# A change to a kernel

A Trainium2 kernel in Tile. Each change is traced through the code before it is run; then its result is given, and at the end why.

## The inputs

The reference program's inputs, by name, type and shape:

~~~text
L0_attn_x: float32 [2, 1024, 512]
L0_attn_w_kv: float32 [512, 128]
L0_attn_b_kv: float32 [128]
L0_attn_w_ku: float32 [128, 256]
L0_attn_b_ku: float32 [256]
L0_attn_w_kr: float32 [512, 256]
L0_attn_b_kr: float32 [256]
L0_attn_w_vu: float32 [128, 512]
L0_attn_b_vu: float32 [512]
L0_attn_w_q: float32 [512, 128]
L0_attn_b_q: float32 [128]
L0_attn_w_qu: float32 [128, 256]
L0_attn_b_qu: float32 [256]
L0_attn_w_qr: float32 [128, 256]
L0_attn_b_qr: float32 [256]
L0_attn_w_o: float32 [512, 512]
L0_attn_b_o: float32 [512]
L0_ffn_W_syn: float32 [2048, 512]
L0_ffn_b_syn: float32 [2048]
L0_ffn_W_out: float32 [512, 2048]
L0_ffn_b_out: float32 [512]
L0_ffn_gamma: float32 [512]
L0_ffn_beta: float32 [512]
~~~

## The kernel

This version passes the check below. Parts that the changes do not touch are left out, as marked.

~~~python
import math
from contextlib import ExitStack
import concourse.bass as bass
import concourse.tile as tile
from concourse import mybir
from concourse.masks import make_identity
from concourse._compat import with_exitstack
F8 = mybir.dt.float8e4
F16 = mybir.dt.float16
BF16 = mybir.dt.bfloat16
F32 = mybir.dt.float32
I32 = mybir.dt.int32
I8 = mybir.dt.int8
AF = mybir.ActivationFunctionType
ALU = mybir.AluOpType
AX = mybir.AxisListType
PSUM = bass.MemoryType.PSUM
DRAM = bass.MemoryType.DRAM
P = 128
B, S, D = 2, 1024, 512
NT = B * S
NTILE = NT // P
NF = 2048
DC = D // P
FC = NF // P
HD = 32
NH = 16
TG = 512
EPS = 1e-5
USC = 1024.0
KTOP = 204
MID = 2 * 199.5 - NF
LAST = 2 * 203 - NF
PASSES = 5
GMAX = 4
NEG = -1e30
NSLAB = 14
NS2 = 14
GROUPS1 = (4, 4, 4, 4)
GROUPS2 = (4, 4, 4, 4)
class Res:
    def __init__(self, n):
        self.free = [0.0] * n
class Phase:
    def __init__(self, older, **sub):
        self.older = older
        self.sub = {k: {c: [cap, 0, n] for c, (cap, n) in v.items()} for k, v in sub.items()}
    def need(self, kind):
        return sum(min(cap, held + left) - held for cap, held, left in self.sub.get(kind, {}).values())
class Thread:
    def __init__(self, gen, prio, now):
        self.gen, self.prio, self.ready = gen, prio, now
        self.done = None
        self.pend = None
class Sched:
    LAT = {"PE": 150, "ACT": 150, "DVE": 120, "POOL": 150, "XT": 2100, "DMA": 2000}
    def __init__(self, pools):
        self.t = {k: 0.0 for k in self.LAT}
        self.live = []
        self.now = 0.0
        self.pools = pools
    def spawn(self, gen, prio):
        th = Thread(gen, prio, self.now)
        self.live.append(th)
        self.advance(th)
        return th
    def granted(self, pend):
        _, kind, ph, c = pend
        free = self.pools[kind].free
        if not free:
            return None
        if ph is not None:
            cap, held, _ = ph.sub[kind][c]
            if held >= cap or len(free) - 1 < sum(o.need(kind) for o in ph.older):
                return None
        return min(free)
    def advance(self, th):
        while True:
            try:
                th.pend = next(th.gen)
            except StopIteration:
                th.done = th.ready
                self.live.remove(th)
                return
            kind = th.pend[0]
            if kind == "rel":
                _, pool, ph, c = th.pend
                self.pools[pool].free.append(th.ready)
                if ph is not None:
                    ph.sub[pool][c][1] -= 1
            elif kind == "wait" and all(e.done is not None for e in th.pend[1]):
                th.ready = max([th.ready] + [e.done for e in th.pend[1]])
            else:
                return
    def run(self):
        while self.live:
            best = None
            for th in self.live:
                kind = th.pend[0]
                if kind == "wait":
                    if any(e.done is None for e in th.pend[1]):
                        continue
                    est = max([th.ready] + [e.done for e in th.pend[1]])
                elif kind == "acq":
                    at = self.granted(th.pend)
                    if at is None:
                        continue
                    est = max(th.ready, at)
                elif kind == "ANY":
                    _, k = min((max(th.ready, self.t[a[0]]) + a[1], n) for n, a in enumerate(th.pend[1]))
                    alt = th.pend[1][k]
                    est = max(th.ready, self.t[alt[0]])
                else:
                    est = max(th.ready, self.t[kind])
                key = (est, th.prio)
                if best is None or key < best[0]:
                    best = (key, th, alt if kind == "ANY" else None)
            assert best is not None, [(t.pend[:2], t.prio) for t in self.live]
            (est, _), th, alt = best
            if alt is not None:
                th.pend = alt
            kind = th.pend[0]
            if kind == "wait":
                th.ready = est
            elif kind == "acq":
                _, pool, ph, c = th.pend
                free = self.pools[pool].free
                free.remove(min(free))
                if ph is not None:
                    ph.sub[pool][c][1] += 1
                    ph.sub[pool][c][2] -= 1
                th.ready = est
            else:
                self.now = max(self.now, est)
                cost = th.pend[1]
                th.pend[2]()
                self.t[kind] = est + cost
                th.ready = est + cost + self.LAT[kind]
            self.advance(th)
def once(eng, cost, fn):
    yield (eng, cost, fn)
class Kernel:
    def __init__(self, ctx, tc, io):
        self.nc, self.tc, self.io = tc.nc, tc, io
        self.const = ctx.enter_context(tc.tile_pool(name="const", bufs=1))
        self.slabs = ctx.enter_context(tc.tile_pool(name="slabs", bufs=NSLAB))
        self.s2s = ctx.enter_context(tc.tile_pool(name="s2s", bufs=NS2))
        self.sm = ctx.enter_context(tc.tile_pool(name="sm", bufs=3))
        self.b2s = ctx.enter_context(tc.tile_pool(name="b2s", bufs=3, space=PSUM))
        self.b1s = ctx.enter_context(tc.tile_pool(name="b1s", bufs=2, space=PSUM))
        self.dram = ctx.enter_context(tc.tile_pool(name="dram", bufs=1, space=DRAM))
    def sched(self):
        s = Sched({"slab": Res(NSLAB), "s2": Res(NS2), "b2": Res(3), "b1": Res(2), "junk": Res(1), "st": Res(1)})
        self.sc = s
        return s
    def c(self, shape, name, dt=F32):
        return self.const.tile(shape, dt, tag=name, name=name)
    def s(self, shape, tag, dt=F32):
        return self.sm.tile(shape, dt, tag=tag, name=tag)
    def slab(self, name):
        return self.slabs.tile([P, NF], F32, tag="slab", name=name)
    def s2(self, name):
        return self.s2s.tile([P, D], F32, tag="s2", name=name)
    def b2(self, name):
        return self.b2s.tile([P, 2, 512], F32, tag="b2", name=name)
    def b1(self, name):
        return self.b1s.tile([P, 512], F32, tag="b1", name=name)
    def rsqrt(self, out, v, n, tag):
        nc = self.nc
        y = self.s([P, n], tag + "y")
        a = self.s([P, n], tag + "a")
        nc.gpsimd.tensor_tensor(y, v, self.mhalf[:, 0:n], op=ALU.pow)
        nc.gpsimd.tensor_tensor(a, y, y, op=ALU.mult)
        nc.gpsimd.tensor_tensor(a, a, v, op=ALU.mult)
        nc.gpsimd.tensor_scalar(a, a, -0.5, 1.5, op0=ALU.mult, op1=ALU.add)
        nc.gpsimd.tensor_tensor(out, y, a, op=ALU.mult)
    def copy(self, out, in_, n):
        nc = self.nc
        return ("ANY", (("DVE", 80 + 0.58 * n, lambda: nc.vector.tensor_copy(out, in_)),
                        ("POOL", 100 + 0.87 * n, lambda: nc.gpsimd.tensor_scalar(out, in_, 1.0, 0.0, op0=ALU.mult, op1=ALU.add)),
                        ("ACT", 210 + 0.84 * n, lambda: nc.scalar.activation(out, in_, AF.Copy))))
    def evac(self, out, in_, n):
        nc = self.nc
        return ("ANY", (("DVE", 80 + 1.05 * n, lambda: nc.vector.tensor_copy(out, in_)),
                        ("ACT", 200 + 0.83 * n, lambda: nc.scalar.activation(out, in_, AF.Copy))))
    def tt(self, out, a, b, op, n):
        nc = self.nc
        return ("ANY", (("DVE", 80 + 1.08 * n, lambda: nc.vector.tensor_tensor(out, a, b, op=op)),
                        ("POOL", 110 + 2.0 * n, lambda: nc.gpsimd.tensor_tensor(out, a, b, op=op))))
    def affine(self, out, in_, add, mul, n):
        nc = self.nc
        return ("ANY", (("DVE", 80 + 0.58 * n, lambda: nc.vector.tensor_scalar(out, in_, add, mul, op0=ALU.add, op1=ALU.mult)),
                        ("POOL", 120 + 1.2 * n, lambda: nc.gpsimd.tensor_scalar(out, in_, add, mul, op0=ALU.add, op1=ALU.mult))))
    def biased(self, out, in_, bs):
        nc = self.nc
        return ("ANY", (("ACT", 720, lambda: nc.scalar.activation(out, in_, AF.Identity, bias=bs)),
                        ("DVE", 620, lambda: nc.vector.tensor_scalar(out, in_, bs, None, op0=ALU.add))))
    def stats(self, x, o):
        b6 = self.s([P, 6], "b6")
        self.nc.vector.bn_stats(b6, x)
        self.nc.vector.bn_aggr(o, b6)
    def constants(self):
        nc = self.nc
        self.mhalf = self.c([P, 8], "mhalf")
        nc.gpsimd.memset(self.mhalf, -0.5)
        self.ones = self.c([P, P], "ones")
        nc.vector.memset(self.ones, 1.0)
        self.t1 = self.c([P, FC, DC, P], "t1", F8)
        self.t2 = self.c([P, DC, FC, P], "t2", F8)
        self.bg = self.c([P, NF], "bg")
        self.iota = self.c([P, GMAX, 8], "iota")
        for j in range(8):
            nc.vector.memset(self.iota[:, :, j], float(NF - 2 * KTOP + 2 + 2 * j))
        self.flag = self.c([P, GMAX], "flag")
        nc.gpsimd.memset(self.flag, 0.0)
        self.b1k = self.c([P, D], "b1k")
        self.gam = self.c([P, D], "gam")
        self.bet = self.c([P, D], "bet")
        self.junk = self.c([P, NF], "junk", I8)
        self.part = self.c([P, 2, 4], "part")
        self.nz = self.c([P, 4], "nz")
        self.hp = self.c([P, 2], "hp")
        self.hn = self.c([P, 2], "hn")
        self.sums = self.c([P, 2], "sums")
    def total(self, ps, part, o):
        nc = self.nc
        nc.tensor.matmul(ps[:, 0:4], self.ones, part, start=True, stop=True)
        nc.vector.tensor_reduce(o, ps[:, 0:4], axis=AX.X, op=ALU.add)
    def chunk(self, ph, ws, wi, q, load, prio):
        nc = self.nc
        yield ("acq", "slab", ph, "w")
        w = ws[q] = self.slab("w")
        yield ("DMA", 5300, lambda: load(w))
        pt = self.part[:, wi, q : q + 1]
        if q % 2 == 0:
            yield ("ACT", 2000, lambda: nc.scalar.activation(self.junk, w, AF.Abs, accum_out=pt))
        else:
            yield ("DVE", 2250, lambda: nc.vector.tensor_reduce(pt, w, axis=AX.X, op=ALU.add, apply_absolute_value=True))
    def thresholds(self, ph, wi, chunks):
        nc = self.nc
        yield ("wait", chunks)
        yield ("acq", "b1", None, None)
        ps = self.b1("ptot")
        s = self.sums[:, wi : wi + 1]
        hp, hn = self.hp[:, wi : wi + 1], self.hn[:, wi : wi + 1]
        yield ("PE", 300, lambda: nc.tensor.matmul(ps[:, 0:4], self.ones, self.part[:, wi, :], start=True, stop=True))
        def f():
            nc.vector.tensor_reduce(s, ps[:, 0:4], axis=AX.X, op=ALU.add)
            nc.vector.tensor_scalar(s, s, 1.0 / (D * NF), None, op0=ALU.mult)
            nc.vector.tensor_scalar(hp, s, 1e-8, 0.5, op0=ALU.add, op1=ALU.mult)
            nc.vector.tensor_scalar(hn, hp, -1.0, None, op0=ALU.mult)
        yield ("DVE", 700, f)
        yield ("rel", "b1", None, None)
    def ternary(self, ph, ws, wi, q, thr, pool):
        nc = self.nc
# ... lines 256 to 261 left out
        if pool:
            yield ("POOL", 4900, lambda: nc.gpsimd.tensor_scalar(a, w, hn, 0.0, op0=ALU.is_lt, op1=ALU.add))
            yield ("POOL", 4900, lambda: nc.gpsimd.tensor_scalar(t, w, hp, 0.0, op0=ALU.is_gt, op1=ALU.add))
            yield ("POOL", 3700, lambda: nc.gpsimd.tensor_tensor(t, t, a, op=ALU.subtract))
        else:
            yield ("DVE", 1250, lambda: nc.vector.tensor_scalar(a, w, hn, None, op0=ALU.is_lt))
            yield ("DVE", 2280, lambda: nc.vector.scalar_tensor_tensor(t, w, hp, a, op0=ALU.is_gt, op1=ALU.subtract))
        yield ("rel", "slab", ph, "w")
        if wi == 0:
            nz = self.nz[:, q : q + 1]
            self.nzt.append(self.sc.spawn(once("ACT", 2000, lambda: nc.scalar.activation(self.junk, t, AF.Abs, accum_out=nz)), -8))
        yield ("XT", 2200, lambda: nc.sync.dma_start_transpose(a.rearrange("p (a n) -> p a n", n=P), t))
        dst = self.t1[:, 4 * q : 4 * q + 4].rearrange("p a c n -> p (a c n)") if wi == 0 else self.t2[:, q].rearrange("p c n -> p (c n)")
# ... lines 275 to 277 left out
            yield ("DVE", 1250, lambda: nc.vector.tensor_copy(dst, a, saturate=False))
# ... lines 279 to 282 left out
        nc, sc, io = self.nc, self.sc, self.io
# ... lines 284 to 296 left out
    def scales(self, thr, bld):
# ... lines 298 to 301 left out
        Z = self.Z = self.c([P, 1], "Z")
# ... lines 303 to 306 left out
        mg = self.c([P, 1], "mg")
        one = self.c([P, GMAX], "one")
        self.init = self.c([P, 3, 2, GMAX], "init")
        tt = self.c([P, 3], "tt")
        yield ("wait", [bld])
        def bstats():
            for i in range(4):
                nc.vector.bn_stats(bst[:, i, :], self.bg[:, i * 512 : (i + 1) * 512])
            nc.vector.bn_aggr(bmv, bst.rearrange("p a b -> p (a b)"))
            nc.vector.tensor_reduce(Z, self.bg, axis=AX.X, op=ALU.max, apply_absolute_value=True)
        yield ("DVE", 4800, bstats)
        yield ("wait", [thr])
        def first():
            nc.vector.scalar_tensor_tensor(Z, s1, float(D) * 1.001, Z, op0=ALU.mult, op1=ALU.add)
            nc.vector.tensor_scalar(Z, Z, 1.0 / 32768.0, 1e-33, op0=ALU.mult, op1=ALU.max)
            nc.vector.reciprocal(g, Z)
            nc.vector.tensor_scalar(self.a1, s1, g, 1.0 / USC, op0=ALU.mult, op1=ALU.mult)
            nc.vector.tensor_scalar(self.bg, self.bg, g, None, op0=ALU.mult)
        yield ("DVE", 2200, first)
        yield ("wait", self.t1r)
        yield ("acq", "b1", None, None)
        ps = self.b1("pnz")
        yield ("PE", 300, lambda: nc.tensor.matmul(ps[:, 0:4], self.ones, self.nz, start=True, stop=True))
        def second():
            nc.vector.tensor_reduce(var, ps[:, 0:4], axis=AX.X, op=ALU.add)
            nc.vector.tensor_scalar(var, var, s1, 1.0 / NF, op0=ALU.mult, op1=ALU.mult)
            nc.vector.scalar_tensor_tensor(var, var, s1, bmv[:, 1:2], op0=ALU.mult, op1=ALU.add)
            nc.vector.tensor_scalar(var, var, 1e-30, None, op0=ALU.max)
        yield ("DVE", 800, second)
        yield ("rel", "b1", None, None)
        yield ("POOL", 2400, lambda: self.rsqrt(sg, var, 1, "rs1"))
        def third():
            nc.vector.tensor_scalar(sg, sg, var, g, op0=ALU.mult, op1=ALU.mult)
            nc.vector.tensor_scalar(mg, bmv[:, 0:1], g, -1.0, op0=ALU.mult, op1=ALU.mult)
            nc.vector.memset(one, 1.0)
            for i, (m, sv) in enumerate(((0.9, MID + 648.0), (-0.9, MID - 648.0), (0.0, 0.0))):
                nc.vector.memset(self.init[:, i, 1, :], sv)
                nc.vector.scalar_tensor_tensor(tt[:, i : i + 1], sg, m - 1.296, mg, op0=ALU.mult, op1=ALU.add)
                nc.vector.tensor_scalar(self.init[:, i, 0, :], one, tt[:, i : i + 1], None, op0=ALU.mult)
        yield ("DVE", 1500, third)
    def outs(self, thr2):
        nc, io = self.nc, self.io
        self.k2 = self.c([P, 1], "k2")
        for dst, name in ((self.b1k, "b_out"), (self.gam, "gamma"), (self.bet, "beta")):
            yield ("DMA", 700, lambda: nc.scalar.dma_start(dst, io[name].partition_broadcast(P)))
        yield ("POOL", 600, lambda: nc.gpsimd.tensor_scalar(self.b1k, self.b1k, USC, 0.0, op0=ALU.mult, op1=ALU.add))
        yield ("POOL", 600, lambda: nc.gpsimd.tensor_scalar(self.gam, self.gam, 0.5, 0.0, op0=ALU.mult, op1=ALU.add))
        yield ("POOL", 600, lambda: nc.gpsimd.tensor_scalar(self.bet, self.bet, 0.5, 0.0, op0=ALU.mult, op1=ALU.add))
        yield ("wait", [thr2, self.scale_r])
        yield ("DVE", 100, lambda: nc.vector.tensor_scalar(self.k2, self.sums[:, 1:2], self.Z, USC, op0=ALU.mult, op1=ALU.mult))
    def ffn_phase(self, older):
        n = NTILE
        return Phase(older, slab={"z": (8, n), "y": (1, n), "h": (2, n), "T": (2, n)},
                     s2={"x": (4, n), "u": (1, n), "uh": (2, n), "uT": (2, n), "v": (4, n), "r": (1, n)})
    def start_ffn(self, ph, groups, src, dst, src_ready, prio, exact=False):
        out, g0 = [], 0
        rdy = self.dst_ready = [None] * NTILE
        for n in groups:
            out.append(self.sc.spawn(self.group(ph, src, dst, src_ready, rdy, g0, n, prio + g0, exact), prio + g0))
            g0 += n
        return out
    def group(self, ph, src, dst, src_ready, rdy, g0, G, prio, exact):
        nc, sc = self.nc, self.sc
        xs = [None] * G
        mv = self.s([P, G, 2], "mv")
        rk = self.s([P, G], "rk")
        nm = self.s([P, G], "nm")
        def load(j):
            yield ("wait", src_ready(g0 + j))
            yield ("acq", "s2", ph, "x")
            x = xs[j] = self.s2("x")
            yield ("DMA", 700, lambda: nc.sync.dma_start(x, src(g0 + j)))
            yield ("DVE", 700, lambda: self.stats(x, mv[:, j, :]))
        ld = [sc.spawn(load(j), prio + 0.1 * j) for j in range(G)]
        yield ("wait", ld)
        def scales():
            ve = self.s([P, G], "ve")
            nc.gpsimd.tensor_scalar(ve, mv[:, :, 1], 1.0, EPS, op0=ALU.mult, op1=ALU.add)
            self.rsqrt(rk, ve, G, "rsl")
            nc.gpsimd.tensor_scalar(rk, rk, USC, 0.0, op0=ALU.mult, op1=ALU.add)
            nc.gpsimd.tensor_scalar(nm, mv[:, :, 0], -1.0, 0.0, op0=ALU.mult, op1=ALU.add)
        yield ("POOL", 2800, scales)
        zs = [None] * G
        fr = [sc.spawn(self.front(ph, xs, zs, nm, rk, j), prio + 0.1 * j) for j in range(G)]
        th = self.s([P, G], "th")
        vs = [None] * G
        mo = self.s([P, G, 2], "mo")
        if exact:
            for j in range(G):
                yield ("wait", [fr[j]])
                yield ("acq", "slab", ph, "y")
                y = self.slab("ye")
                yield ("DVE", 120000, lambda: self.exact(zs[j], y, th[:, j : j + 1]))
                yield ("rel", "slab", ph, "y")
        else:
            yield from self.search(ph, zs, fr, th, G, prio)
        tl = [sc.spawn(self.tail(ph, src, g0 + j, zs, vs, th, nm, rk, mo, j), prio - 20 + 0.1 * j) for j in range(G)]
        yield ("wait", tl)
        ro = self.s([P, G], "ro")
        nb = self.s([P, G], "nb")
        def oscales():
            vo = self.s([P, G], "vo")
            nc.gpsimd.tensor_scalar(vo, mo[:, :, 1], 1.0, EPS * USC * USC, op0=ALU.mult, op1=ALU.add)
            self.rsqrt(ro, vo, G, "rso")
            nc.gpsimd.tensor_tensor(nb, mo[:, :, 0], ro, op=ALU.mult)
            nc.gpsimd.tensor_scalar(nb, nb, -1.0, 0.0, op0=ALU.mult, op1=ALU.add)
        yield ("POOL", 2800, oscales)
        fin = [sc.spawn(self.final(ph, src, dst, g0 + j, vs[j], nb[:, j : j + 1], ro[:, j : j + 1]), prio - 20 + 0.1 * j) for j in range(G)]
        for j in range(G):
            rdy[g0 + j] = fin[j]
    def exact(self, z, y, th):
        nc = self.nc
        m = self.s([P, 8], "em")
        nc.vector.max(m, z)
        src = z
        for r in range(KTOP // 8):
            nc.vector.match_replace(y, m, src, NEG)
            nc.vector.max(m, y)
            src = y
        nc.vector.tensor_scalar(th, m[:, (KTOP - 1) % 8 : (KTOP - 1) % 8 + 1], 0.0, None, op0=ALU.max)
    def search(self, ph, zs, fr, th, G, prio):
        nc = self.nc
        st = self.s([P, 3, 2, G], "stt")
        lo, hi, tc_ = st[:, 0], st[:, 1], st[:, 2]
        yield ("wait", [self.scale_r])
        yield ("DVE", 100, lambda: nc.vector.tensor_copy(st, self.init[:, :, :, 0:G]))
        sv = tc_[:, 1, :]
        def sign(j):
            nc.scalar.activation(self.junk, zs[j], AF.Sign, bias=tc_[:, 0, j : j + 1], accum_out=tc_[:, 1, j : j + 1])
        def bracket():
            mb = self.s([P, G], "mb", I32)
            mn = self.s([P, G], "mn", I32)
            nc.vector.tensor_scalar(mb, sv, MID, None, op0=ALU.is_gt)
            nc.vector.tensor_scalar(mn, sv, MID, None, op0=ALU.is_le)
            nc.vector.copy_predicated(lo, mb.unsqueeze(1).to_broadcast([P, 2, G]), tc_)
            nc.vector.copy_predicated(hi, mn.unsqueeze(1).to_broadcast([P, 2, G]), tc_)
        def update():
            bracket()
            d = self.s([P, 2, G], "d")
            nc.vector.tensor_tensor(d, hi, lo, op=ALU.subtract)
            r = self.s([P, G], "r")
            nc.vector.reciprocal(r, d[:, 1, :])
            w = self.s([P, G], "w")
            nc.vector.scalar_tensor_tensor(w, lo[:, 1, :], -MID, d[:, 0, :], op0=ALU.add, op1=ALU.mult)
            nc.vector.tensor_tensor(w, w, r, op=ALU.mult)
            nc.vector.tensor_tensor(tc_[:, 0, :], lo[:, 0, :], w, op=ALU.subtract)
        t = self.s([P, G], "t")
        def settle():
            bracket()
            mp = self.s([P, G], "mp", I32)
            nc.vector.tensor_scalar(mp, lo[:, 1, :], LAST + 0.25, None, op0=ALU.is_gt)
            nc.vector.copy_predicated(lo, mp.unsqueeze(1).to_broadcast([P, 2, G]), hi)
            nc.vector.tensor_scalar(t, lo[:, 0, :], -1.0, None, op0=ALU.mult)
# ... lines 460 to 466 left out
        for j in range(G):
            yield ("acq", "slab", ph, "y")
            y = self.slab("y")
            yield ("DVE", 2280, lambda: nc.vector.scalar_tensor_tensor(y, zs[j], t[:, j : j + 1], zs[j], op0=ALU.is_le, op1=ALU.mult))
            yield ("DVE", 2220, lambda: nc.vector.max(m8[:, j, :], y))
            yield ("rel", "slab", ph, "y")
        eq = self.s([P, G, 8], "eq")
        q = self.s([P, G], "q")
        def pick():
            nc.vector.tensor_tensor(eq, m8, t.unsqueeze(2).to_broadcast([P, G, 8]), op=ALU.is_equal)
            nc.vector.tensor_reduce(q, eq, axis=AX.X, op=ALU.add)
            nc.vector.tensor_tensor(q, q, lo[:, 1, :], op=ALU.subtract)
            oh = self.s([P, G, 8], "oh")
            nc.vector.tensor_tensor(oh, self.iota[:, 0:G], q.unsqueeze(2).to_broadcast([P, G, 8]), op=ALU.is_equal)
            nc.vector.tensor_tensor(oh, oh, m8, op=ALU.mult)
            nc.vector.tensor_reduce(th, oh, axis=AX.X, op=ALU.add)
            nc.vector.tensor_scalar(th, th, 0.0, None, op0=ALU.max)
        yield ("DVE", 1500, pick)
        def flags():
            fl = self.flag[:, 0:G]
            f = self.s([P, G], "f")
            nc.gpsimd.tensor_scalar(f, q, float(NF - 2 * KTOP + 1), 0.0, op0=ALU.is_lt, op1=ALU.add)
            nc.gpsimd.tensor_tensor(fl, fl, f, op=ALU.add)
            f = self.s([P, G], "f")
            nc.gpsimd.tensor_scalar(f, q, float(NF - 2 * KTOP + 17), 0.0, op0=ALU.is_gt, op1=ALU.add)
            nc.gpsimd.tensor_tensor(fl, fl, f, op=ALU.add)
            nc.gpsimd.tensor_tensor(fl, fl, eq[:, :, 7], op=ALU.add)
# ... lines 494 to 522 left out
            def mm():
                for c in range(DC):
                    for k in range(2):
                        for n in range(2):
                            q = 2 * h + n
                            nc.tensor.matmul(zp[:, n, :], uT[:, k, c, :], self.t1[:, 4 * q : 4 * q + 4, c, :],
                                             start=(c == 0 and k == 0), stop=(c == DC - 1 and k == 1))
# ... lines 530 to 533 left out
            yield ("DVE", 1200, lambda: nc.vector.scalar_tensor_tensor(
                z[:, hs], zp.rearrange("p a b -> p (a b)"), self.a1, self.bg[:, hs], op0=ALU.mult, op1=ALU.add))
            yield ("rel", "b2", None, None)
    def tail(self, ph, src, i, zs, vs, th, nm, rk, mo, j):
        nc, sc = self.nc, self.sc
        z = zs[j]
        yield ("DVE", 2280, lambda: nc.vector.scalar_tensor_tensor(z, z, th[:, j : j + 1], z, op0=ALU.is_ge, op1=ALU.mult))
# ... lines 541 to 563 left out
            def mm():
                for c in range(FC):
                    nc.tensor.matmul(po, hT[:, k, c, :], self.t2[:, :, c, :], start=(k == 0 and c == 0), stop=(k == 1 and c == FC - 1))
            yield ("PE", 3500, mm)
        yield ("rel", "slab", ph, "T")
        yield ("DVE", 660, lambda: nc.vector.scalar_tensor_tensor(v, po, self.k2, v, op0=ALU.mult, op1=ALU.add))
        yield ("rel", "b1", None, None)
        yield ("DVE", 700, lambda: self.stats(v, mo[:, j, :]))
    def final(self, ph, src, dst, i, v, nb, ro):
        nc = self.nc
        yield ("acq", "s2", ph, "r")
        r = self.s2("r")
        yield ("DMA", 700, lambda: nc.sync.dma_start(r, src(i)))
        yield self.tt(r, r, self.bet, ALU.add, D)
        yield ("ANY", (("ACT", 700, lambda: nc.scalar.activation(v, v, AF.Identity, bias=nb, scale=ro)),
                       ("DVE", 380, lambda: nc.vector.tensor_scalar(v, v, ro, nb, op0=ALU.mult, op1=ALU.add)),
                       ("POOL", 560, lambda: nc.gpsimd.tensor_scalar(v, v, ro, nb, op0=ALU.mult, op1=ALU.add))))
        yield self.tt(v, v, self.gam, ALU.mult, D)
        yield self.tt(v, v, r, ALU.add, D)
        yield ("rel", "s2", ph, "r")
        yield ("DMA", 700, lambda: nc.sync.dma_start(dst(i), v))
        yield ("rel", "s2", ph, "v")
    def attn_constants(self):
        nc, io = self.nc, self.io
        self.wkv = self.c([P, DC, 128], "wkv")
        self.wkr = self.c([P, DC, 256], "wkr")
        self.wq = self.c([P, DC, 128], "wq")
        self.wku = self.c([P, 256], "wku")
        self.wqu = self.c([P, 2, 256], "wqu")
        self.wvu = self.c([P, D], "wvu")
        self.wo = self.c([P, 4, D], "wo")
        self.bvu = self.c([P, D], "bvu")
        self.bo = self.c([P, D], "bo")
        self.bcol = self.c([P, 10], "bcol")
        self.ident = self.c([P, P], "ident")
        self.identb = self.c([P, P], "identb", BF16)
        self.mask = self.c([P, P], "mask", BF16)
        self.maskT = self.c([P, P], "maskT", BF16)
        self.oner = self.c([3, TG], "oner", F16)
        self.kscr = [self.dram.tile([2, D, TG], F16, tag=f"kscr{t}", name=f"kscr{t}") for t in range(NT // TG)]
        self.qscr = [self.dram.tile([2, D, TG], F16, tag=f"qscr{t}", name=f"qscr{t}") for t in range(NT // TG)]
        make_identity(nc, self.ident)
        nc.vector.tensor_copy(self.identb, self.ident)
        nc.gpsimd.memset(self.mask, 0.0)
        nc.gpsimd.affine_select(out=self.mask, in_=self.mask, pattern=[[-1, P]], base=0, channel_multiplier=1, compare_op=ALU.is_ge, fill=NEG)
        nc.gpsimd.memset(self.maskT, 0.0)
        nc.gpsimd.affine_select(out=self.maskT, in_=self.maskT, pattern=[[1, P]], base=0, channel_multiplier=-1, compare_op=ALU.is_ge, fill=NEG)
        self.one16 = self.c([P, HD], "one16", F16)
        nc.vector.memset(self.one16, 1.0)
        nc.vector.memset(self.oner, 1.0)
    def load_attn(self):
        nc, io = self.nc, self.io
        def rows(t, a):
            return lambda: nc.sync.dma_start(t, io[a].rearrange("(c p) d -> p c d", p=P))
        def col(i, a, n):
            return lambda: nc.sync.dma_start(self.bcol[:, i : i + n], io[a].rearrange("(c p) -> p c", p=P))
        for cost, f in ((900, rows(self.wkv, "w_kv")), (1500, rows(self.wkr, "w_kr")), (900, rows(self.wq, "w_q")),
                        (2500, rows(self.wo, "w_o")),
                        (700, lambda: nc.sync.dma_start(self.wku, io["w_ku"])),
                        (700, lambda: nc.sync.dma_start(self.wqu[:, 0, :], io["w_qu"])),
                        (700, lambda: nc.sync.dma_start(self.wqu[:, 1, :], io["w_qr"])),
                        (900, lambda: nc.sync.dma_start(self.wvu, io["w_vu"])),
                        (700, col(0, "b_kv", 1)), (700, col(1, "b_q", 1)), (700, col(2, "b_ku", 2)), (700, col(4, "b_kr", 2)),
                        (700, col(6, "b_qu", 2)), (700, col(8, "b_qr", 2)),
                        (700, lambda: nc.sync.dma_start(self.bvu, io["b_vu"].partition_broadcast(P))),
                        (700, lambda: nc.sync.dma_start(self.bo, io["b_o"].partition_broadcast(P)))):
            yield ("DMA", cost, f)
        sc = 1.0 / math.sqrt(HD)
        yield ("POOL", 800, lambda: nc.gpsimd.tensor_scalar(self.wqu, self.wqu, sc, 0.0, op0=ALU.mult, op1=ALU.add))
        yield ("POOL", 200, lambda: nc.gpsimd.tensor_scalar(self.bcol[:, 6:10], self.bcol[:, 6:10], sc, 0.0, op0=ALU.mult, op1=ALU.add))
    def attn_phase(self, older):
        n = NT // TG
        return Phase(older, slab={"X": (1, n), "S": (1, 2 * n), "V": (3, n), "O": (1, n), "K": (2, 4 * n), "Q": (2, 4 * n), "H": (2, 4 * sum(4 * (t % 2 + 1) for t in range(n))), "P": (2, 4 * sum(4 * (t % 2 + 1) for t in range(n)))},
                     s2={"x": (4, 4 * n), "l": (2, 2 * n), "o": (3, 4 * n), "d": (1, 4 * n), "v": (1, 4 * n)})
    def start_attn(self, ph, src, dst, src_ready, prio):
        self.v = [None] * (NT // TG)
        self.scr_ready = [None] * (NT // TG)
        self.att_ready = [None] * NTILE
        return self.sc.spawn(self.attn(ph, src, dst, src_ready, prio), prio)
    def attn(self, ph, src, dst, src_ready, prio):
        sc = self.sc
        wl = sc.spawn(self.load_attn(), prio)
        prev_vs = None
        quads = []
        for t in range(NT // TG):
            pj = sc.spawn(self.project(ph, src, src_ready, t, wl, [pj] if t else [], prio + 10 * t), prio + 10 * t)
            outT = [None]
            qs = []
            for c in range(4):
                sp = {}
                a = sc.spawn(self.spass(ph, t, c, pj, sp, prio + 10 * t + c), prio + 10 * t + c)
                b = sc.spawn(self.stpass(ph, t, c, a, sp, outT, quads[-1:], prio + 10 * t + c - 5), prio + 10 * t + c - 5)
                quads.append(b)
                qs.append(b)
            op = sc.spawn(self.oproj(ph, t, qs, outT, src, dst, prio + 10 * t - 6), prio + 10 * t - 6)
            self.fin = getattr(self, "fin", []) + [op]
        yield ("wait", self.fin)
    def project(self, ph, src, src_ready, t, wl, before, prio):
        nc, sc = self.nc, self.sc
        yield ("wait", before)
        xs = [None] * 4
        mv = self.s([P, 4, 2], "amv")
        rk = self.s([P, 4], "ark")
        nm = self.s([P, 4], "anm")
        def load(j):
            i = 4 * t + j
            yield ("wait", src_ready(i))
            yield ("acq", "s2", ph, "x")
            x = xs[j] = self.s2("ax")
            yield ("DMA", 700, lambda: nc.sync.dma_start(x, src(i)))
            yield ("DVE", 700, lambda: self.stats(x, mv[:, j, :]))
        ld = [sc.spawn(load(j), prio) for j in range(4)]
        yield ("wait", ld)
        def scales():
            ve = self.s([P, 4], "ve")
            nc.gpsimd.tensor_scalar(ve, mv[:, :, 1], 1.0, EPS, op0=ALU.mult, op1=ALU.add)
            self.rsqrt(rk, ve, 4, "rsl")
            nc.gpsimd.tensor_scalar(nm, mv[:, :, 0], -1.0, 0.0, op0=ALU.mult, op1=ALU.add)
        yield ("POOL", 2600, scales)
        yield ("acq", "slab", ph, "X")
        xT = self.slab("xT").rearrange("p (c n) -> p c n", c=DC)
        def tr(j):
            x = xs[j]
            yield self.affine(x, x, nm[:, j : j + 1], rk[:, j : j + 1], D)
            yield ("acq", "b2", None, None)
            ps = self.b2("ptr")
            def f():
                for c in range(DC):
                    nc.tensor.transpose(ps[:, 0, c * P : (c + 1) * P], x[:, c * P : (c + 1) * P], self.ident)
            yield ("PE", 440, f)
            yield ("rel", "s2", ph, "x")
            yield self.evac(xT[:, :, j * P : (j + 1) * P], ps[:, 0, :].rearrange("p (c n) -> p c n", c=DC), D)
            yield ("rel", "b2", None, None)
        trs = [sc.spawn(tr(j), prio) for j in range(4)]
        yield ("wait", trs + [wl])
# ... lines 699 to 701 left out
        ql = self.s2("ql")
        yield ("acq", "b2", None, None)
        ps = self.b2("plat")
        def lat():
            for i, w in ((0, self.wkv), (1, self.wq)):
                for c in range(DC):
                    nc.tensor.matmul(ps[:, i, :], w[:, c, :], xT[:, c, :], start=(c == 0), stop=(c == DC - 1))
        yield ("PE", 3440, lat)
        yield self.biased(ckv, ps[:, 0, :], self.bcol[:, 0:1])
        yield self.biased(ql, ps[:, 1, :], self.bcol[:, 1:2])
        yield ("rel", "b2", None, None)
        kst, qst = [None], [None]
        def half(st, m, kind, first, last, bias, scr):
            if first:
                yield ("acq", "slab", ph, "S")
                st[0] = self.slab("stage").bitcast(F16).rearrange("p (k c n) -> p k c n", k=2, c=4)
            yield ("acq", "b2", None, None)
            ps = self.b2("pqk")
            def mm():
                for i in range(2):
                    if kind == "kr":
                        for c in range(DC):
                            nc.tensor.matmul(ps[:, i, :], self.wkr[:, c, i * P : (i + 1) * P], xT[:, c, :], start=(c == 0), stop=(c == DC - 1))
                    else:
                        w, r = {"ku": (self.wku, ckv), "qu": (self.wqu[:, 0, :], ql), "qr": (self.wqu[:, 1, :], ql)}[kind]
                        nc.tensor.matmul(ps[:, i, :], w[:, i * P : (i + 1) * P], r, start=True, stop=True)
            yield ("PE", 3440 if kind == "kr" else 860, mm)
            for i in range(2):
# ... lines 730 to 732 left out
                yield ("DVE", 640, lambda: nc.vector.scalar_tensor_tensor(lo, ps[:, i, :], bs, hi, op0=ALU.add, op1=ALU.subtract))
# ... lines 734 to 739 left out
        def keys():
            yield from half(kst, 0, "ku", True, False, 2, self.kscr[t])
            yield from half(kst, 1, "kr", False, True, 4, self.kscr[t])
        def queries():
            yield from half(qst, 0, "qu", True, False, 6, self.qscr[t])
            yield from half(qst, 1, "qr", False, True, 8, self.qscr[t])
# ... lines 746 to 751 left out
                def mm():
                    for i in range(2):
                        j = 2 * h + i
                        nc.tensor.matmul(pv[:, i, :], ckv[:, j * P : (j + 1) * P], self.wvu, start=True, stop=True)
# ... lines 756 to 759 left out
                    yield ("DVE", 620, lambda: nc.vector.tensor_tensor(vf, pv[:, i, :], self.bvu, op=ALU.add))
# ... lines 761 to 769 left out
    def spass(self, ph, t, c, pj, sp, prio):
        nc, sc = self.nc, self.sc
# ... lines 772 to 788 left out
        for qb in range(4):
            nk = base + (qb + 1) * P
            step = 2 if nk <= 512 else 1
            for h0 in range(0, 4, step):
                yield ("acq", "b2", None, None)
                ps = self.b2("psc")
                def mm():
                    for h in range(h0, h0 + step):
                        for n0 in range(0, nk, 512):
                            n1 = min(nk, n0 + 512)
                            last = n1 == nk
                            o = ps[:, h - h0, 0:n1] if step == 2 else ps[:, n0 // 512, 0 : n1 - n0]
                            nc.tensor.matmul(o, qs[0:96, h, qb * P : (qb + 1) * P], ks[0:96, h, n0:n1], start=True, stop=not last)
                            if last:
                                nc.tensor.matmul(o[:, n1 - n0 - P : n1 - n0], self.identb, self.mask, start=False, stop=True)
                yield ("PE", step * (60 + 0.43 * nk + 60), mm)
                if step == 2:
                    f = lambda: nc.vector.tensor_reduce(sh[:, qb, h0 : h0 + 2], ps[:, :, 0:nk], axis=AX.X, op=ALU.max, negate=True)
                else:
                    f = lambda: nc.vector.tensor_reduce(sh[:, qb, h0 : h0 + 1], ps.rearrange("p a b -> p (a b)")[:, 0:nk], axis=AX.X, op=ALU.max, negate=True)
                yield ("DVE", 80 + 1.05 * nk * step, f)
                yield ("rel", "b2", None, None)
        pc = self.s([P, 4, 3, 4], "pc", F16)
        r1 = self.s([P, 4, 4], "r1")
        def pieces():
            nc.vector.tensor_copy(pc[:, :, 0, :], sh)
            nc.vector.tensor_tensor(r1, sh, pc[:, :, 0, :], op=ALU.subtract)
            nc.vector.tensor_copy(pc[:, :, 1, :], r1)
            nc.vector.tensor_tensor(pc[:, :, 2, :], r1, pc[:, :, 1, :], op=ALU.subtract)
        yield ("DVE", 800, pieces)
        yield ("acq", "b2", None, None)
        pt = self.b2("pshift")
        def tr():
            for qb in range(4):
                nc.tensor.matmul(pt[0:12, 0, qb * P : (qb + 1) * P], pc[:, qb].rearrange("p a b -> p (a b)"), self.identb, start=True, stop=True)
        yield ("PE", 250, tr)
        sT = self.sm.tile([12, TG], F16, tag="sT", name="sT", bufs=2)
        yield ("ACT", 640, lambda: nc.scalar.activation(sT, pt[0:12, 0, :], AF.Copy))
        yield ("rel", "b2", None, None)
        yield ("DMA", 700, lambda: nc.sync.dma_start(qs[96:99, :, :], sT))
    def stpass(self, ph, t, c, sready, sp, outT, before, prio):
        nc, sc = self.nc, self.sc
        b = t * TG // S
        t0 = b * S // TG
        base = (t - t0) * TG
        nkb = (base + TG) // P
        yield ("wait", [sready] + before)
        ks, qs = sp["ks"], sp["qs"]
        if outT[0] is None:
            yield ("acq", "slab", ph, "O")
            outT[0] = self.slab("outT").rearrange("p (c n) -> p c n", c=4)
        yield ("acq", "b1", None, None)
        po = self.b1("pnum")
        yield ("acq", "b1", None, None)
        pd = self.b1("pden")
        def block(kb):
            q0 = max(0, kb * P - base)
            w = TG - q0
            yield ("acq", "slab", ph, "P")
            pt = self.slab("pt").rearrange("p (h n) -> p h n", h=4)
            yield ("acq", "slab", ph, "H")
            pq = self.slab("pq").bitcast(F16).rearrange("p (k h n) -> p k h n", k=2, h=4)
            def pair(hp):
                yield ("acq", "b2", None, None)
                ps = self.b2("pst")
                def mm():
                    for i in range(2):
                        h = 2 * hp + i
                        diag = kb * P >= base
                        nc.tensor.matmul(ps[:, i, q0:TG], ks[0:99, h, kb * P : (kb + 1) * P], qs[0:99, h, q0:TG], start=True, stop=not diag)
                        if diag:
                            nc.tensor.matmul(ps[:, i, q0 : q0 + P], self.identb, self.maskT, start=False, stop=True)
                yield ("PE", 2 * (20 + 0.43 * w), mm)
                pp = pt[:, 2 * hp : 2 * hp + 2]
                yield ("ACT", 220 + 1.66 * w, lambda: nc.scalar.activation(pp[:, :, q0:TG], ps[:, :, q0:TG], AF.Exp))
                yield ("rel", "b2", None, None)
                pi, ph_, pl = pp[:, :, q0:TG], pq[:, 0, 2 * hp : 2 * hp + 2, q0:TG], pq[:, 1, 2 * hp : 2 * hp + 2, q0:TG]
                yield self.copy(ph_, pi, 2 * w)
                yield self.tt(pl, pi, ph_, ALU.subtract, 2 * w)
            pr = [sc.spawn(pair(hp), prio + 0.01 * kb) for hp in range(2)]
            yield ("wait", pr)
            yield ("rel", "slab", ph, "P")
            v = self.v[t0 + kb // 4]
            def av():
                for o, m, k in ((po, 0, 0), (po, 1, 0), (po, 0, 1), (pd, None, 0), (pd, None, 1)):
                    st = kb == 0 and k == 0 and m != 1
                    sp_ = kb == nkb - 1 and k == 1
                    for h in range(4):
                        d0 = (4 * c + h) * HD
                        w_ = self.one16 if m is None else v[:, kb % 4, m, d0 : d0 + HD]
                        nc.tensor.matmul(o[32 * h : 32 * h + 32, q0:TG], w_, pq[:, k, h, q0:TG], start=st, stop=sp_, tile_position=(0, 32 * h))
            yield ("PE", 5 * (60 + 0.42 * w), av)
            yield ("rel", "slab", ph, "H")
        bl = [sc.spawn(block(kb), prio + 0.01 * kb) for kb in range(nkb)]
        yield ("wait", bl)
        yield ("rel", "slab", ph, "K")
        yield ("rel", "slab", ph, "Q")
        yield ("acq", "s2", ph, "d")
        rd = self.s2("rden")
        yield ("DVE", 620, lambda: nc.vector.reciprocal(rd, pd))
        yield ("rel", "b1", None, None)
        yield ("DVE", 620, lambda: nc.vector.tensor_tensor(outT[0][:, c, :], po, rd, op=ALU.mult))
        yield ("rel", "b1", None, None)
        yield ("rel", "s2", ph, "d")
        if c == 3 and (t + 1) % (S // TG) == 0:
            for _ in range(S // TG):
                yield ("rel", "slab", ph, "V")
    def oproj(self, ph, t, qs, outT, src, dst, prio):
        nc, sc = self.nc, self.sc
        def one(j):
            i = 4 * t + j
            yield ("wait", qs[:3])
            yield ("acq", "s2", ph, "o")
            x = self.s2("ox")
            yield ("DMA", 700, lambda: nc.sync.dma_start(x, src(i)))
            yield ("POOL", 1230, lambda: nc.gpsimd.tensor_tensor(x, x, self.bo, op=ALU.add))
            yield ("wait", qs)
            yield ("acq", "b2", None, None)
            ps = self.b2("po2")
            def mm():
                for c in range(4):
                    nc.tensor.matmul(ps[:, 0, :], outT[0][:, c, j * P : (j + 1) * P], self.wo[:, c, :], start=(c == 0), stop=(c == 3))
            yield ("PE", 1720, mm)
            yield ("DVE", 620, lambda: nc.vector.tensor_tensor(x, ps[:, 0, :], x, op=ALU.add))
            yield ("rel", "b2", None, None)
            yield ("DMA", 700, lambda: nc.sync.dma_start(dst(i), x))
            yield ("rel", "s2", ph, "o")
        th = [sc.spawn(one(j), prio) for j in range(4)]
        for j in range(4):
            self.att_ready[4 * t + j] = th[j]
        yield ("wait", th)
        yield ("rel", "slab", ph, "O")
@with_exitstack
def tile_macaron(ctx, tc, x, w_kv, b_kv, w_ku, b_ku, w_kr, b_kr, w_vu, b_vu, w_q, b_q, w_qu, b_qu, w_qr, b_qr, w_o, b_o,
# ... lines 923 to 930 left out
    x1 = [k.dram.tile([P, D], F32, tag=f"x1_{i}", name=f"x1_{i}") for i in range(NTILE)]
    x2 = [k.dram.tile([P, D], F32, tag=f"x2_{i}", name=f"x2_{i}") for i in range(NTILE)]
    def rows(t):
        return lambda i: t[i * P : (i + 1) * P, :]
    def run(exact):
        sc = k.sched()
        ph = Phase([])
        if not exact:
            ph = Phase([], slab={"w": (8, 8), "t": (3, 8)})
            sc.spawn(k.prepare(ph), -10)
        f1 = k.ffn_phase([ph])
        g1 = k.start_ffn(f1, GROUPS1, rows(xf), lambda i: x1[i], lambda i: [], 0, exact)
        r1 = k.dst_ready
        at = k.attn_phase([f1])
        k.start_attn(at, lambda i: x1[i], lambda i: x2[i], lambda i: ready(r1, i), 100)
        r2 = k.att_ready
        f2 = k.ffn_phase([f1, at])
        k.start_ffn(f2, GROUPS2, lambda i: x2[i], rows(of), lambda i: ready(r2, i), 200, exact)
        sc.run()
    class Ready:
        def __init__(self, lst, i):
            self.lst, self.i = lst, i
        @property
        def done(self):
            th = self.lst[self.i]
            return None if th is None else th.done
    def ready(lst, i):
        return [Ready(lst, i)]
    with tc.manual_schedule():
        k.constants()
        k.attn_constants()
        run(False)
_INS = ['L0_attn_x', 'L0_attn_w_kv', 'L0_attn_b_kv', 'L0_attn_w_ku', 'L0_attn_b_ku', 'L0_attn_w_kr', 'L0_attn_b_kr', 'L0_attn_w_vu',
        'L0_attn_b_vu', 'L0_attn_w_q', 'L0_attn_b_q', 'L0_attn_w_qu', 'L0_attn_b_qu', 'L0_attn_w_qr', 'L0_attn_b_qr', 'L0_attn_w_o',
        'L0_attn_b_o', 'L0_ffn_W_syn', 'L0_ffn_b_syn', 'L0_ffn_W_out', 'L0_ffn_b_out', 'L0_ffn_gamma', 'L0_ffn_beta']
_OUTS = [((2, 1024, 512), 'float32')]
def kernel(**inputs):
    import numpy as _np
    import concourse.bacc as _bacc
    import concourse.tile as _tile
    from concourse import mybir as _mybir
    from concourse.bass_utils import run_bass_kernel_spmd as _run
    nc = _bacc.Bacc("TRN2", target_bir_lowering=False, num_devices=1)
    arrays, args = {}, []
    for name in _INS:
        a = _np.ascontiguousarray(inputs[name])
        arrays[f"in_{name}_dram"] = a
        args.append(nc.dram_tensor(f"in_{name}_dram", a.shape, _mybir.dt.from_np(a.dtype), kind="ExternalInput").ap())
    for i, (shape, dtype) in enumerate(_OUTS):
        dt = _mybir.dt.from_np(_np.dtype(dtype))
        args.append(nc.dram_tensor(f"out_{i}_dram", shape, dt, kind="ExternalOutput").ap())
    with _tile.TileContext(nc) as tc:
        tile_macaron(tc, *args)
    r = _run(nc, [arrays], core_ids=[0])
    got = tuple(r.results[0][f"out_{i}_dram"] for i in range(len(_OUTS)))
    return got[0]
~~~

## The check

Each version is built for the chip and then run in the instruction-level simulator with its race detector on. The run must end, and the outputs must be finite and agree with the reference within bounds. A version can fail by a data race, a semaphore race, a deadlock, NaN or inf, wrong values, a read of memory that it has not written, or a refusal by the build. The simulator fills memory that was never written with NaN and refuses most reads of bytes that still belong to an earlier tile. Tile gives a tile its slot at its first write; tiles of one tag take their slots in the order in which the code first writes them, while other ready work may be reordered; a deadlock over slots is found when the kernel is built.

## Change 1, to the kernel above

~~~diff
--- before.py
+++ after.py
@@ -34,6 +34,7 @@
 PASSES = 5
 GMAX = 4
 NEG = -1e30
+PRICE = {"DVE": 4.0, "POOL": 1.0, "ACT": 1.5}
 NSLAB = 14
 NS2 = 14
 GROUPS1 = (4, 4, 4, 4)
@@ -107,7 +108,7 @@
                         continue
                     est = max(th.ready, at)
                 elif kind == "ANY":
-                    _, k = min((max(th.ready, self.t[a[0]]) + a[1], n) for n, a in enumerate(th.pend[1]))
+                    _, k = min((max(th.ready, self.t[a[0]]) + a[1] * PRICE[a[0]], n) for n, a in enumerate(th.pend[1]))
                     alt = th.pend[1][k]
                     est = max(th.ready, self.t[alt[0]])
                 else:
@@ -150,7 +151,7 @@
         self.b1s = ctx.enter_context(tc.tile_pool(name="b1s", bufs=2, space=PSUM))
         self.dram = ctx.enter_context(tc.tile_pool(name="dram", bufs=1, space=DRAM))
     def sched(self):
-        s = Sched({"slab": Res(NSLAB), "s2": Res(NS2), "b2": Res(3), "b1": Res(2), "junk": Res(1), "st": Res(1)})
+        s = Sched({"slab": Res(NSLAB), "s2": Res(NS2), "b2": Res(3), "b1": Res(2), "junk": Res(1), "grp": Res(3)})
         self.sc = s
         return s
     def c(self, shape, name, dt=F32):
@@ -222,10 +223,15 @@
         self.hp = self.c([P, 2], "hp")
         self.hn = self.c([P, 2], "hn")
         self.sums = self.c([P, 2], "sums")
-    def total(self, ps, part, o):
-        nc = self.nc
-        nc.tensor.matmul(ps[:, 0:4], self.ones, part, start=True, stop=True)
-        nc.vector.tensor_reduce(o, ps[:, 0:4], axis=AX.X, op=ALU.add)
+    def missed(self):
+        nc = self.nc
+        ps = self.b1("pmiss")
+        nc.tensor.matmul(ps[:, 0:GMAX], self.ones, self.flag, start=True, stop=True)
+        n = self.c([P, 1], "nmiss")
+        m = self.c([P, 1], "miss", I32)
+        nc.vector.tensor_reduce(n, ps[:, 0:GMAX], axis=AX.X, op=ALU.add)
+        nc.vector.tensor_copy(m, n)
+        return m
     def chunk(self, ph, ws, wi, q, load, prio):
         nc = self.nc
         yield ("acq", "slab", ph, "w")
@@ -368,6 +374,8 @@
     def group(self, ph, src, dst, src_ready, rdy, g0, G, prio, exact):
         nc, sc = self.nc, self.sc
         xs = [None] * G
+        yield ("wait", src_ready(g0))
+        yield ("acq", "grp", None, None)
         mv = self.s([P, G, 2], "mv")
         rk = self.s([P, G], "rk")
         nm = self.s([P, G], "nm")
@@ -414,6 +422,8 @@
         fin = [sc.spawn(self.final(ph, src, dst, g0 + j, vs[j], nb[:, j : j + 1], ro[:, j : j + 1]), prio - 20 + 0.1 * j) for j in range(G)]
         for j in range(G):
             rdy[g0 + j] = fin[j]
+        yield ("wait", fin)
+        yield ("rel", "grp", None, None)
     def exact(self, z, y, th):
         nc = self.nc
         m = self.s([P, 8], "em")
@@ -637,6 +647,7 @@
                      s2={"x": (4, 4 * n), "l": (2, 2 * n), "o": (3, 4 * n), "d": (1, 4 * n), "v": (1, 4 * n)})
     def start_attn(self, ph, src, dst, src_ready, prio):
         self.v = [None] * (NT // TG)
+        self.fin = []
         self.scr_ready = [None] * (NT // TG)
         self.att_ready = [None] * NTILE
         return self.sc.spawn(self.attn(ph, src, dst, src_ready, prio), prio)
@@ -656,7 +667,7 @@
                 quads.append(b)
                 qs.append(b)
             op = sc.spawn(self.oproj(ph, t, qs, outT, src, dst, prio + 10 * t - 6), prio + 10 * t - 6)
-            self.fin = getattr(self, "fin", []) + [op]
+            self.fin.append(op)
         yield ("wait", self.fin)
     def project(self, ph, src, src_ready, t, wl, before, prio):
         nc, sc = self.nc, self.sc
@@ -960,6 +971,11 @@
         k.constants()
         k.attn_constants()
         run(False)
+        missed = k.missed()
+    v = nc.values_load(missed[0:1, 0:1])
+    with tc.If(v > 0):
+        with tc.manual_schedule():
+            run(True)
 _INS = ['L0_attn_x', 'L0_attn_w_kv', 'L0_attn_b_kv', 'L0_attn_w_ku', 'L0_attn_b_ku', 'L0_attn_w_kr', 'L0_attn_b_kr', 'L0_attn_w_vu',
         'L0_attn_b_vu', 'L0_attn_w_q', 'L0_attn_b_q', 'L0_attn_w_qu', 'L0_attn_b_qu', 'L0_attn_w_qr', 'L0_attn_b_qr', 'L0_attn_w_o',
         'L0_attn_b_o', 'L0_ffn_W_syn', 'L0_ffn_b_syn', 'L0_ffn_W_out', 'L0_ffn_b_out', 'L0_ffn_gamma', 'L0_ffn_beta']
~~~

### Trace

1. The hunks, in order.
- `PRICE`: a new table keyed "DVE", "POOL", "ACT".
- `Sched.run`: the "ANY" choice weighs cost by `PRICE`. This moves `copy`, `evac`, `tt`, `affine`, `biased` and the normalise op in `final` between engines and changes emission order.
- `sched`: resource "st" is replaced by "grp" with 3 tokens.
- `total` is removed. `missed` is added: PSUM tile tag "b1" `[P,512]`, columns 0:4; const tiles `nmiss` F32 `[P,1]` and `miss` I32 `[P,1]`; it reads `self.ones` and `self.flag`.
- `group` head: a wait on `src_ready(g0)` and an acquire of "grp" before the `sm` tiles `mv`, `rk`, `nm`.
- `group` tail: a wait on `fin`, then a release of "grp".
- `start_attn` resets `self.fin`; `attn` appends to it.
- `tile_macaron`: `missed()`, `values_load`, and a `tc.If(v > 0)` block tracing `run(True)`, which emits `exact` (tags "em", slab "ye") for the first time.

2. Is every engine chosen by `PRICE` present and legal? All "ANY" alternatives name DVE, POOL or ACT, so the lookup has a key each time. `copy` with n=1024 on idle engines: DVE 674×4=2696, POOL 991, ACT 1070×1.5=1605, so POOL wins. `tt` with n=512: DVE 633×4=2532, POOL 1134, so POOL wins. `affine` with n=512: DVE 377×4=1508, POOL 734, so POOL wins. The Trainium skill's page "PSUM — Partial Sum Buffer" states that GpSimd cannot touch PSUM. `evac` and `biased` read PSUM and offer only DVE and ACT. The printed POOL-capable calls use SBUF alone: `self.copy(ph_, pi, 2 * w)` and `self.tt(pl, pi, ph_, ...)` on slabs, `affine(x, x, ...)` on an s2 tile, and `r`, `v`, `bet`, `gam` in `final`. Calls inside `front`, `tail`, `project` and `half` are partly left out.

3. Do the removed names leave users behind? No printed line calls `total`; `thresholds` and `scales` spell out their own matmul. No printed line acquires "st"; lines 460 to 466 of `search` are left out.

4. Can "grp" stall the Python scheduler? With `ph` None, `granted` returns `min(free)` whenever a token is free. In f1, `src_ready` gives `[]`, so groups g0=0,4,8 take the three tokens and g0=12 waits. `need("slab")` for f1 still counts g0=12's remaining tiles, so `at` and f2 cannot take slabs that f1 needs. An f2 group acquires only after `ready(r2, g0)`. For g0=0 this needs `oproj` t=0, which needs x1 tiles 0..3, which are the finals of f1 group 0. That group then releases its token, and g0=12 is grantable at that release time, earlier than any f2 wait completes. In f2, g0=0,4,8 may hold tokens while attention for t=3 proceeds, and attention takes no "grp". Group g0=12 takes the token freed by f2 g0=0. No cycle forms among the printed lines.

5. Does the late finish of `group` change any waiter? `rdy[g0 + j] = fin[j]` is still set before `yield ("wait", fin)`, so consumers see the same threads. `g1` is unused in the printed `run`. At most three groups are now live against `bufs=3` of `sm`. `mv`, `rk`, `nm`, `th`, `mo`, `ro`, `nb` each need one slot per group, so the fourth group's first write follows the release of an earlier group's tile. This narrows slot pressure.

6. Can the new emission order deadlock on shared `sm` tags? "ve", "rsly", "rsla", "b6" are written and consumed inside one closure. "amv", "ark", "anm" are serialised by `[pj] if t else []`. `sT` has `bufs=2`; it is written by `nc.scalar.activation(sT, pt[0:12, 0, :], AF.Copy)` and read by the DMA emitted next by the same thread. Two slab "Q" tokens bound the live `spass` threads, though that acquire sits in left-out lines 772 to 788. Slabs, s2, b1 and b2 are released in the model only after their last reader is emitted, for example `reciprocal(rd, pd)` before `("rel", "b1")`. Emission order therefore stays a valid order for slots.

7. Are the `av` accumulations still ordered? `block(kb)` threads share `po` and `pd`; `st` is true only at kb=0, k=0, m≠1. If a later block were emitted first, kb=0's start would clear its sum. Blocks acquire "P" and "H" (cap 2) with priority `prio + 0.01 * kb`, so kb=0 and kb=1 run together. For t=0, kb=0 has w=512 and kb=1 has w=384; for t=1, both have w=512. With w=384 block 1 is cheaper: POOL `tt` costs 110+2×768=1646 against 2158 for block 0. Block 0's pairs start first and its two Exp ops take ACT first (1070 each), so block 1 trails by about 2100 on ACT. Block 0's copies queue first on POOL or spill to ACT or DVE, and its subtractions queue first on POOL or spill to DVE. Block 1's `tt` could spill to an idle DVE while block 0's last `tt` waits on POOL, but `run` emits by earliest `est`, and block 0's `tt` is ready earlier. Its end is start+2158 on POOL; block 1's last `tt` on DVE costs 80+1.08×768=909 after a copy. The margin is near zero and depends on engine load from overlapping phases. No line forces the order, so an inversion is possible and not shown to be certain. It would give wrong values for queries 128..511.

8. `missed`: who writes its inputs? `self.ones` is set by `nc.vector.memset(self.ones, 1.0)` and `self.flag` by `nc.gpsimd.memset(self.flag, 0.0)` over all `[P, GMAX]`. The matmul has `start=True` and writes `ps[:, 0:4]`; the reduce reads only those columns. After `run(False)` both b1 slots have had their last readers. The F32 to I32 copy holds a small whole count. `values_load` is not shown in use elsewhere, and the Trainium skill does not say how it is ordered after `tensor_copy(m, n)`.

9. The `If` body. It must build even when skipped. `run(True)` skips `prepare`, so it reuses `t1`, `t2`, `bg`, `a1`, `k2`, `gam`, `bet`, `b1k`, all written in the first run. `load_attn` reloads `wqu` and `bcol` before rescaling them, so the scale is applied once. `self.fin = []` drops threads of the old scheduler. `exact` runs 25 rounds of `match_replace` and `max`, removing 200 values; `(204-1) % 8 = 3` picks the 204th largest. `y` is written whole in round 0 from `z`. Pools are reused, so SBUF grows only by "em", `nmiss` and `miss`. With `flag` zero the body is skipped; otherwise it recomputes `of` whole.

10. Weighing. No fault is certain. The riskiest new accesses are the `values_load` of `miss`, which follows its writer `nc.vector.tensor_copy(m, n)`, and the first build of the `If` body. The possible `av` inversion of step 7 comes next; only block 0's head start under `prio + 0.01 * kb` holds it off. The forecast is a pass, with build refusal and wrong values as the main alternatives.

Verdict before the run: it passes the check (chance of passing: 57 in 100).

### Result

The version read memory that it had not written, or went out of bounds.

~~~text
RuntimeError: Attempt to read data for psum tensor pnum_2974 (id: 88) accessed memory that's potentially conflicting with
  - po_2635 (line 168, id: 61)
~~~

## Trying a fix

Step 7 found this. A later block's `av`, emitted before kb=0, accumulates with `start=False` into `pnum_2974` (id 88), whose bytes still belong to `po_2635` (id 61), likely the tail's b1 tile; line 168 is likely the `b1` helper. `PRICE` set it off.

~~~diff
--- before.py
+++ after.py
@@ -889,4 +889,5 @@
                         w_ = self.one16 if m is None else v[:, kb % 4, m, d0 : d0 + HD]
                         nc.tensor.matmul(o[32 * h : 32 * h + 32, q0:TG], w_, pq[:, k, h, q0:TG], start=st, stop=sp_, tile_position=(0, 32 * h))
+            yield ("wait", bl[max(0, kb - 1) : kb])
             yield ("PE", 5 * (60 + 0.42 * w), av)
             yield ("rel", "slab", ph, "H")
~~~

Each `av` is now emitted after the previous block's, so kb=0 opens `po` and `pd` over all 512 columns and the last block closes them. `bl` is bound before any block resumes. A block now holds its "H" slab longer; two later blocks holding both "H" places would stall block 0, but `prio + 0.01 * kb` favours the lower block. The `values_load` of `miss` remains the main risk, since the run stopped before it. Chance of passing: 83 in 100.

The patched version passed the check.

The pass bears out that the missing order between the `av` closures was the fault. The patched version was not run on a chip. The patch orders more than needed: middle blocks could add in any sequence after block 0, and it gives up that freedom while "H" slabs are held longer. "`PRICE` set it off" is unproven, as "grp" also shifts emission and neither was run alone. The tile of `po_2635` comes from left-out lines, so placing it in `tail` was a guess.

## Why change 1 failed

The deciding rule is in the Trainium skill's "PSUM — Partial Sum Buffer": a matmul without `first_mm` adds where the bit is set, and a later `first_mm` clears the bits of its bank in the quadrants that it writes, and overwrites its output. Before the change only modelled timing put block 0 first. A chip would likely be harmed silently: block 0's start overwrites columns `0:TG`, dropping the earlier block's terms (not run).

The trace in hindsight. Step 7 reached the place: "No line forces the order, so an inversion is possible and not shown to be certain." Its arithmetic holds (2158, 1646, 909, 1070), but it covers one idle-engine case out of the 16 `stpass` calls of `run(False)` (4 values of t × 4 of c), and an inversion in any one of them fails the run. That block 0's `tt` "is ready earlier" does not settle the order either: for "ANY", `est` is the later of `th.ready` and the time of the chosen engine, so block 1's `tt` on a free DVE can go out before block 0's on a busy POOL.

It then assumed the form: "It would give wrong values for queries 128..511." It never asked what the early `start=False` matmul reads. `po` is a fresh tile in a two-slot tag, so its slot can hold an earlier tile's bytes, and the simulator refuses that read before any value is compared. The range also holds only for `base` 0; for t=1 and t=3, `q0` is 0 for kb=1 and all 512 queries are hit.

Step 10 ranked this below `values_load` and the `If` build, resting a pass on a "head start", although `prio` only breaks ties in `key = (est, th.prio)`. The patched version keeps both of those and passes.

To carry over. When a change alters costs or resources in a scheduler that decides emission order, check each PSUM accumulation shared by several threads for a wait, or another fixed order, that puts the `start=True` matmul first. Without one the order rests on modelled times that the change can turn over: follow the emission order of every such group before forecasting a pass, and ask whose bytes an early `start=False` matmul would meet.
